# A change to a kernel

A Trainium2 kernel in raw Bass. Each change is traced through the code before it is run; then its result is given, and at the end why.

## The inputs

The reference program's inputs, by name, type and shape:

~~~text
x: float32 [3125, 128]
src: int32 [100000]
dst: int32 [100000]
edge_type_4: int32 [100000]
edge_weight: float32 [100000]
L0_gnn_W1w: float32 [128, 128]
L0_gnn_W1b: float32 [128]
L0_gnn_U1w: float32 [128, 128]
L0_gnn_U1b: float32 [128]
L0_gnn_W2w: float32 [128, 128]
L0_gnn_W2b: float32 [128]
L0_gnn_U2w: float32 [128, 128]
L0_gnn_U2b: float32 [128]
L0_gnn_W3w: float32 [128, 128]
L0_gnn_W3b: float32 [128]
L0_gnn_U3w: float32 [128, 128]
L0_gnn_U3b: float32 [128]
L0_gnn_bn_g: float32 [128]
L0_gnn_bn_b: float32 [128]
L0_gnn_m_w0: float32 [128, 128]
L0_gnn_m_b0: float32 [128]
L0_gnn_m_bng: float32 [128]
L0_gnn_m_bnb: float32 [128]
L0_gnn_m_w1: float32 [128, 128]
L0_gnn_m_b1: float32 [128]
L1_gnn_W: float32 [4, 128, 128]
L1_gnn_attn_src: float32 [4, 4, 32]
L1_gnn_attn_dst: float32 [4, 4, 32]
L1_gnn_bias: float32 [128]
L1_gnn_ln_gamma: float32 [128]
L1_gnn_ln_beta: float32 [128]
L2_gnn_q_w: float32 [128, 128]
L2_gnn_q_b: float32 [128]
L2_gnn_k_w: float32 [128, 128]
L2_gnn_v_w: float32 [128, 128]
L2_gnn_out_w: float32 [128, 128]
L2_gnn_out_b: float32 [128]
L2_gnn_g1: float32 [128]
L2_gnn_b1: float32 [128]
L2_gnn_lin1_w: float32 [512, 128]
L2_gnn_lin1_b: float32 [512]
L2_gnn_lin2_w: float32 [128, 512]
L2_gnn_lin2_b: float32 [128]
L2_gnn_g2: float32 [128]
L2_gnn_b2: float32 [128]
L3_gnn_Wm: float32 [257, 128]
L3_gnn_bm: float32 [128]
L3_gnn_W1: float32 [256, 128]
L3_gnn_b1: float32 [128]
L3_gnn_W2: float32 [128, 128]
L3_gnn_b2: float32 [128]
~~~

## The kernel

This version passes the check below. Parts that the changes do not touch are left out, as marked.

~~~python
from contextlib import ExitStack, contextmanager
import concourse.bass as bass
from concourse import mybir
F32 = mybir.dt.float32
F16 = mybir.dt.float16
BF16 = mybir.dt.bfloat16
I32 = mybir.dt.int32
ALU = mybir.AluOpType
ACT = mybir.ActivationFunctionType
AX = mybir.AxisListType
P = 128
N, D, E = 3125, 128, 100000
# ... lines 13 to 15 left out
HALF = 14
BODY = 2 * HALF
TURNS = 28
# ... lines 19 to 22 left out
RING = 4
# ... lines 24 to 26 left out
GROUP = 3
# ... lines 28 to 33 left out
HOTS = 4
TABS = 4
SLOT = 132
# ... lines 37 to 41 left out
BATCH = FOUND * P
LEAD = 7
assert PLACED % HOTS == 0 and GROUPS % DEEP == 0 and POOLED % TABS == 0 and sum(SIZES) + PER_HALF == HALF and N == 2 * HALF_N + 1
REL, H1, D1 = 4, 4, 32
RH = REL * H1
# ... lines 47 to 68 left out
def spread(ap, axis, shape):
    return ap.unsqueeze(axis).broadcast_to(shape)
def hold(eng, sem, value):
    eng.wait_ge(sem, value)
    eng.nop(nofuse=True)
# ... lines 74 to 76 left out
    def sem(name):
        sems.append(nc.alloc_semaphore(f"{of}_{name}"))
        return sems[-1]
# ... lines 80 to 84 left out
def allocate(nc, ctx):
    m = Memory()
    def sb(name, shape, dt=F32):
        return ctx.enter_context(nc.sbuf_tensor(name, shape, dt))
# ... lines 89 to 121 left out
    m.arena = sb("arena", [P, ARENA])
    m.psum = ctx.enter_context(nc.psum_tensor("psum", [P, 8, 512], F32))
# ... lines 124 to 155 left out
def setup_phase(nc, m, I):
    with phase(nc, "setup_phase") as sem:
        A = Arena(m)
# ... lines 159 to 195 left out
        hot_made = [sem(f"hot_made{h}") for h in range(2)]
# ... lines 197 to 206 left out
        with nc.Block() as block:
            @block.gpsimd
            def _(eng):
# ... lines 210 to 235 left out
                eng.memset(neutral[:, R1 - RH:R1 + D], -BIG).then_inc(const, 1)
# ... lines 237 to 247 left out
            def _(eng):
# ... lines 249 to 260 left out
                eng.dma_start(m.rows2[EP:EP + 1, :], neutral[0:1, R1 - RH - D - H2:R1 - RH + H2]).then_inc(zeroed, 16)
# ... lines 262 to 307 left out
            def _(eng):
# ... lines 309 to 312 left out
                with eng.Fori(0, TURNS) as i:
                    for h in range(2):
                        eng.wait_ge(hot_made[h], 2 * i + 2)
# ... lines 316 to 324 left out
                eng.matmul(ps[:, 5, 0:P], whole.broadcast_to([P, P]), m.ident[:, :], start=True, stop=True).then_inc(whole_done, 1)
# ... lines 326 to 344 left out
            def _(eng):
# ... lines 346 to 364 left out
                with eng.Fori(0, TURNS) as i:
                    for h in range(2):
                        eng.wait_ge(hot_free[h], i + 1)
                        eng.tensor_tensor(hot_lo[h], spread(iota, 1, [P, HALF, P]),
                                          spread(lo[:, bass.ds(i * BODY + h * HALF, HALF)], 2, [P, HALF, P]), ALU.is_equal).then_inc(hot_made[h], 1)
                        eng.tensor_tensor(hot_hi[h], spread(iota[:, 0:NB], 1, [P, HALF, NB]),
                                          spread(hi[:, bass.ds(i * BODY + h * HALF, HALF)], 2, [P, HALF, NB]), ALU.is_equal).then_inc(hot_made[h], 1)
# ... lines 372 to 431 left out
def layer0_edges(nc, m, I):
    with phase(nc, "layer0_edges") as sem:
        A = Arena(m)
# ... lines 435 to 442 left out
        hot = [A(N + 1, dt=BF16)[:, 0:N] for _ in range(HOTS)]
# ... lines 444 to 452 left out
        sums = ps[:, 7, 0:GROUP * SLOT].rearrange("p (k c) -> p k c", c=SLOT)
# ... lines 454 to 459 left out
        weighed = sem("x_weighed")
# ... lines 461 to 463 left out
        hot_made = sem("one_hots_made")
        put = sem("columns_placed")
        ranked = sem("rows_named")
        summed = sem("rows_summed")
# ... lines 468 to 475 left out
        with nc.Block() as block:
            @block.sync
            def _(eng):
# ... lines 479 to 503 left out
                eng.wait_ge(dst_cleared, 16 * (RH // 4))
# ... lines 505 to 525 left out
            def _(eng):
                eng.memset(zeros, 0.0).then_inc(cleared, 1)
                eng.tensor_scalar(order_floor, m.order_w[:, 0:1], 2.5, None, ALU.mult).then_inc(order_set, 1)
                for b in range(DEEP):
                    eng.tensor_copy(xv[b][:, :, D:D + 1], spread(m.order_w[:, 0:1], 1, [P, GROUP, 1])).then_inc(order_set, 1)
                eng.wait_ge(order_set, 1 + DEEP)
                eng.engine_nop().then_inc(passed, POOLED)
                eng.engine_nop().then_inc(carried, 1)
                eng.engine_nop().then_inc(ranked, 1)
                eng.engine_nop().then_inc(eq_made, 1)
# ... lines 536 to 554 left out
                def one_hot(i, n):
                    of, s = (old_marks, placed(n + GROUPS)) if n < 0 else (marks, placed(n))
                    eng.wait_ge(put, i * PLACED + n + 1 + PLACED - HOTS)
                    eng.tensor_scalar(hot[n % HOTS], m.node_ids, of[:, CENTRED, s:s + 1], None, ALU.is_equal).then_inc(hot_made, 1)
                def group(i, g, started):
# ... lines 560 to 569 left out
                    eng.wait_ge(summed, i * GROUPS + g + 1)
                    at, k = grouped(g)[0], len(grouped(g))
                    eng.tensor_tensor(eq[g % DEEP][:, 0:k, :], keys[h][:, at % HALF:at % HALF + k, :],
                                      spread(marks[:, CENTRED, at:at + k], 2, [P, k, P]), ALU.is_equal).then_inc(eq_made, 1)
# ... lines 574 to 583 left out
                def turn(i, started):
# ... lines 585 to 589 left out
                    else:
                        eng.engine_nop().then_inc(staged, 1)
# ... lines 592 to 603 left out
                last = TURNS - 1
# ... lines 605 to 611 left out
            def _(eng):
# ... lines 613 to 615 left out
                eng.nop().then_inc(summed, DEEP)
                eng.nop().then_inc(put, PLACED)
                eng.wait_ge(order_set, 1 + DEEP)
                def place(i, n):
                    eng.wait_ge(hot_made, i * PLACED + n + 1)
# ... lines 621 to 626 left out
                def turn(i, started):
                    for g in range(GROUPS):
                        eng.wait_ge(eq_made, i * GROUPS + g + 2)
                        eng.wait_ge(weighed, i * BODY + grouped(g)[-1] + 2)
# ... lines 631 to 633 left out
                        t.then_inc(summed, 1)
# ... lines 635 to 642 left out
            def _(eng):
                eng.nop().then_inc(weighed, 1)
                eng.nop().then_inc(kept, 1)
                eng.wait_ge(order_set, 1 + DEEP)
                def keep_rows(i, v):
                    i, v = (i - 1, v + GROUPS) if v < 0 else (i, v)
                    k = len(grouped(v))
                    eng.wait_ge(summed, i * GROUPS + v + 1 + DEEP)
                    eng.wait_ge(passed, rows_free(i, v))
                    eng.activation(rows[v][:, 0:k, 0:D + 1], sums[:, 0:k, 0:D + 1], ACT.Copy).then_inc(kept, 1)
# ... lines 653 to 655 left out
                def turn(i, started):
                    eng.wait_ge(weighed, i * BODY + 1)
                    eng.activation(vals, m.val[:, bass.ds(i * BODY, BODY)], ACT.Copy).then_inc(vals_staged, 1)
                    eng.wait_ge(vals_staged, i + 1)
                    for g in range(GROUPS):
                        h, q = g // PER_HALF, g // 2
                        eng.wait_ge(summed, i * GROUPS + g + 1)
                        for k, s in enumerate(grouped(g)):
                            eng.wait_ge(carried, i * BODY + s + 2)
                            eng.activation(xv[g % DEEP][:, k, 0:D], xr[h][:, s % HALF, :], ACT.Copy, scale=vals[:, s:s + 1]).then_inc(weighed, 1)
# ... lines 666 to 669 left out
                        eng.activation(xp[q][:, g % 2, :], xr[h][:, s % HALF, :], ACT.Copy, scale=vals[:, s:s + 1]).then_inc(weighed, 1)
                        if g % 2:
                            eng.wait_ge(weighed, i * BODY + s + 2)
# ... lines 673 to 684 left out
    def __init__(self, eng, sem, start=0):
        self.eng, self.sem, self.n = eng, sem, start
    def put(self, ins):
        ins.then_inc(self.sem, 1)
        self.n += 1
    def wait(self):
        self.eng.wait_ge(self.sem, self.n)
    def then(self, ins):
        self.put(ins)
        self.wait()
# ... lines 695 to 697 left out
    for step in range(len(CHUNKS) + len(stages) - 1):
# ... lines 699 to 701 left out
def layer0_nodes(nc, m, I):
    with phase(nc, "layer0_nodes") as sem:
        A = Arena(m)
# ... lines 705 to 712 left out
        sd_b, scale, shift = A(1), A(1), A(1)
# ... lines 714 to 754 left out
        with nc.Block() as block:
            @block.sync
            def _(eng):
# ... lines 758 to 762 left out
                for b in range(NB):
                    eng.wait_ge(tab_h, b + 1)
                    eng.wait_ge(tab_e, b + 1)
                    eng.dma_start(m.table1.rearrange("(b p r) f -> b p r f", p=P, r=REL)[b], tab[b % TAB_TILES]).then_inc(stored[b % TAB_TILES], 16)
# ... lines 767 to 779 left out
            def _(eng):
# ... lines 781 to 829 left out
                def tables(k):
                    eng.wait_ge(x_k, k + 1)
                    for b in range(*blocks(k)):
# ... lines 833 to 837 left out
                        eng.matmul(ps[:, 6 + b % 2, 0:2 * RH], xb, w_att, start=True, stop=True).then_inc(tab_sum, 1)
# ... lines 839 to 844 left out
            def _(eng):
# ... lines 846 to 863 left out
                for k, (at, n) in enumerate(CHUNKS):
                    eng.activation(hT[:, at:at + n], oT[:, at:at + n], ACT.Relu, bias=shift, scale=scale).then_inc(h_made, 1)
# ... lines 866 to 871 left out
                for k, (at, n) in enumerate(CHUNKS):
                    eng.activation(h2T[:, at:at + n], gT[:, at:at + n], ACT.Relu, bias=shift, scale=scale).then_inc(h2_made, 1)
# ... lines 874 to 889 left out
            def _(eng):
# ... lines 891 to 894 left out
                for k in range(2):
                    v.then(eng.tensor_tensor(fold, m.w_rel[:, :, :].rearrange("p r f -> p (r f)"), attn[:, k, :], ALU.mult))
                    v.then(eng.tensor_reduce(w_att[:, k * RH:(k + 1) * RH], fold.rearrange("p (a d) -> p a d", d=D1), AX.X, ALU.add))
                eng.engine_nop().then_inc(att_made, 1)
                v.then(eng.tensor_tensor(m.xN[:, :, :], m.xN[:, :, :], spread(m.rows[:, ROWS.index("L0_gnn_m_b1"), :], 1, [P, NB, D]), ALU.add))
# ... lines 900 to 912 left out
                def norm(var, root, scaled, g, b):
# ... lines 914 to 917 left out
                    v.then(eng.tensor_tensor(scale, sd_b, c(g), ALU.mult))
                    v.then(eng.tensor_tensor(sd_b, mv_b[:, 0:1], scale, ALU.mult))
# ... lines 920 to 932 left out
                def outputs(k):
# ... lines 934 to 943 left out
                    eng.engine_nop().then_inc(varn, 1)
                def norm_behind(k):
# ... lines 946 to 951 left out
                    eng.engine_nop().then_inc(x_made, 1)
                def scores(k):
                    for b in range(*blocks(k)):
# ... lines 955 to 957 left out
                        sc = ps[:, 6 + b % 2, 0:2 * RH]
                        eng.tensor_copy(tab[b % TAB_TILES][:, :, D:HS], sc[:, 0:RH].rearrange("p (r h) -> p r h", h=H1)).then_inc(tab_e, 1)
                        eng.tensor_copy(ed[:, b, :], sc[:, RH:2 * RH]).then_inc(ed_made, 1)
                in_turns((outputs, None, norm_behind, None, scores))
# ... lines 962 to 964 left out
        self.before = before
# ... lines 966 to 968 left out
COLS = HALF + 1
def maxima_step(eng, step, resets, e, fwd, top, gap):
    n = fwd.shape[1] * COLS
    def flat(t):
        return t.rearrange("p a t -> p (a t)")
    if step == 0:
        return eng.tensor_copy(e[:, :, 0:1], fwd[:, :, HALF:COLS])
    if step == 1:
        return eng.tensor_tensor_scan(flat(fwd), resets[:, 0:n], flat(e), -BIG, ALU.add, ALU.max)
    if step == 2:
        return eng.tensor_tensor_scan(flat(top)[:, ::-1], resets[:, 1:n + 1][:, ::-1], flat(fwd)[:, ::-1], -BIG, ALU.add, ALU.max)
    return eng.scalar_tensor_tensor(out=gap, in0=top, scalar=FLOOR, in1=e, op0=ALU.max, op1=ALU.subtract)
# ... lines 981 to 989 stand in the diff
        states = A(2 * HALF * R1)
# ... lines 991 to 1006 stand in the diff
        all_keeps = [A(RH * COLS) for _ in range(2)]
        resets = [A(RH * COLS + 1) for _ in range(2)]
        hot = [A(HALF, REL) for _ in range(2)]
        idx = [A(HALF, dt=I32) for _ in range(RING)]
        ed_first = A(RH)
        SUM, MAX = REL * D, REL * D + RH
# ... lines 1013 to 1018 stand in the diff
        landed = [sem(f"features_landed{k}") for k in range(RING)]
        stored, rows_free = sem("states_stored"), sem("states_free")
        def nth(i, k):
            return i * RING + k
        def half(i, k):
            return (i + k // RING, k % RING)
        def sums_before(i, k):
            return i * (RING * SUMS1) + (k + 1) * SUMS1
        def weighed_before(i, k):
# ... lines 1028 to 1033 stand in the diff
            return t[:, :, 1:COLS].rearrange("p a t -> p t a")
        with nc.Block() as block:
            @block.sync
            def _(eng):
                for c in range(2):
                    eng.dma_start(ed_all[:, c * T // 2:(c + 1) * T // 2, :], lanes(m.seg_dst)[:, c * T // 2:(c + 1) * T // 2, :]).then_inc(ed_in[c], 16)
                with eng.Fori(0, LOOPS) as i:
                    for k in range(RING):
                        hold(eng, summed, sums_before(i, k) + SUMS1)
                        hold(eng, filled, 2 * nth(i, k) + 4)
                        eng.dma_start(lanes(m.rows1)[:, edges(i, k), :], rows[k % 2]).then_inc(stored, 16)
                        hold(eng, stored, 16 * RING * i + 16 * k + 16)
                        eng.nop().then_inc(rows_free, 1)
            @block.gpsimd
            def _(eng):
                eng.indirect_dma_start(out=ed_first, out_offset=None, in_=m.dst1,
                                       in_offset=bass.IndirectOffsetOnAxis(ap=m.lane_first[:, 0:1], axis=0)).then_inc(ed_first_in, 16)
                with eng.Fori(0, LOOPS) as i:
# ... lines 1052 to 1058 stand in the diff
            @block.scalar
            def _(eng):
                def over_heads(t):
                    return t[:, 0:RH * COLS].rearrange("p (a t) -> p a t", t=COLS)[:, :, 1:COLS]
                def stage_resets(i, k):
                    eng.activation(over_heads(resets[k % 2]), spread(m.reset[:, edges(i, k)], 1, [P, RH, HALF]), ACT.Copy).then_inc(marks, 1)
                def stage_keeps(i, k):
                    eng.activation(over_heads(all_keeps[k % 2]), spread(m.keep[:, edges(i, k)], 1, [P, RH, HALF]), ACT.Copy).then_inc(kept, 1)
                    eng.activation(keeps[k % 2], m.keep[:, edges(i, k)], ACT.Copy).then_inc(kept, 1)
                def fill(k):
                    eng.activation(rows[k % 2][:, :, SUM:MAX], inner(sums[k % 2]), ACT.Copy).then_inc(filled, 1)
                    eng.activation(rows[k % 2][:, :, MAX:R1], inner(top[k]), ACT.Copy).then_inc(filled, 1)
                for k in range(RING):
                    eng.activation(idx[k], m.src_rel[:, k * HALF:(k + 1) * HALF], ACT.Copy).then_inc(staged[k], 1)
                eng.nop().then_inc(masked, RING * MASKED1)
                eng.wait_ge(begun, 8)
                for k in range(2):
                    stage_resets(0, k)
                stage_keeps(0, 0)
                def exponentials(i, k):
                    hold(eng, landed[k], 16 * HALF * (i + 1))
                    eng.activation(idx[k], m.src_rel[:, edges(i, RING + k)], ACT.Copy).then_inc(staged[k], 1)
# ... lines 1081 to 1106 stand in the diff
                eng.wait_ge(summed, sums_before(LOOPS, 0))
                fill(RING - 1)
            @block.vector
            def _(eng):
                f = Steps(eng, begun)
                for h in range(2):
                    f.put(eng.memset(resets[h], -BIG))
                    f.put(eng.memset(all_keeps[h], 0.0))
                    f.put(eng.memset(sums[h], 0.0))
                f.put(eng.memset(fwd, -BIG))
                f.put(eng.memset(top[RING - 1], -BIG))
# ... lines 1118 to 1123 stand in the diff
                    t0, t1 = c * T // 2, (c + 1) * T // 2
                    eng.wait_ge(ed_in[c], 16)
                    if c:
                        eng.wait_ge(ed_steps, RH)
                    for k in range(RH):
                        before = ed_all[:, t0 - 1, k:k + 1] if c else ed_first[:, k:k + 1]
                        eng.tensor_tensor_scan(ed_all[:, t0:t1, k], m.keep[:, t0:t1], ed_all[:, t0:t1, k], before, ALU.mult, ALU.add).then_inc(ed_steps, 1)
                eng.wait_ge(ed_steps, 2 * RH)
                ed4 = ed_all.rearrange("p t (r a) -> p t r a", a=H1)
                eng.tensor_tensor(ed4, ed4, spread(m.other_rel[:, :, :], 3, [P, T, REL, H1]), ALU.add).then_inc(ed_steps, 1)
                eng.wait_ge(ed_steps, 2 * RH + 1)
                f.then(eng.tensor_reduce(ed, ed_all.rearrange("p t (r a) -> p t a r", a=H1), AX.X, ALU.max))
                f.then(eng.memset(rows[1][:, HALF - 1, :], 0.0))
                def score(i, k, step):
                    now = e[:, :, 1:COLS]
                    eng.wait_ge(scored, SCORES1 * nth(i, k) + step + 1)
                    if step == 0:
                        eng.wait_ge(landed[k], 16 * HALF * (i + 1))
                        eng.wait_ge(marks, nth(i, k) + 1)
                        ins = eng.tensor_tensor(score4, feat[k][:, :, D:HS], ed[:, edges(i, k), :], ALU.add)
                    elif step == 1:
                        ins = eng.scalar_tensor_tensor(out=score4, in0=score4, scalar=0.2, in1=score4, op0=ALU.mult, op1=ALU.max)
                    elif step == 2:
                        ins = eng.tensor_tensor(now.rearrange("p (r a) t -> p t r a", a=H1), spread(score4, 2, [P, HALF, REL, H1]),
                                                spread(m.other_rel[:, edges(i, k), :], 3, [P, HALF, REL, H1]), ALU.add)
                    else:
                        ins = maxima_step(eng, step - 3, resets[k % 2], e, fwd, top[k], gap[k % 2])
                    ins.then_inc(scored, 1)
# ... lines 1152 to 1167 stand in the diff
                    row, before = rows[h], rows[1 - h][:, HALF - 1, :]
# ... lines 1169 to 1191 stand in the diff
                    for step in range(SCORES1):
# ... lines 1193 to 1200 stand in the diff
                for k in range(RING):
                    add_up(LOOPS - 1, k, weighs=k + 1 < RING, scores=k + 2 < RING)
                eng.wait_ge(filled, 2 * nth(LOOPS, 0) + 2)
                f.then(eng.tensor_copy(m.lane_end[:, 0:R1], rows[1][:, HALF - 1, :]))
def carry_sums(nc, m, states, chunks, heads):
    with phase(nc, f"carry_sums_{heads}") as sem:
        A = Arena(m)
        W, C, H, DH = chunks * P, chunks, heads, P // heads
        R = W + 2 * C * H
        wide = [A(3, P) for _ in range(C)]
        run = [A(3, P + 1) for _ in range(C)]
        ex = [A(2, P) for _ in range(C)]
        add = [A(2, P) for _ in range(C)]
# ... lines 1214 to 1217 left out
        ps = m.psum
# ... lines 1219 to 1221 left out
        exps_of, exped = sem("exponents"), sem("exponentials")
# ... lines 1223 to 1227 left out
        with nc.Block() as block:
# ... lines 1229 to 1249 left out
            def _(eng):
                for c in range(C):
                    eng.wait_ge(exps_of, c + 1)
                    eng.activation(ex[c], ex[c], ACT.Exp).then_inc(exped, 1)
                eng.wait_ge(merge_of, 1)
                eng.activation(dm, dm, ACT.Exp).then_inc(merge_exp, 1)
            @block.vector
            def _(eng):
                v = Steps(eng, vec)
                end = m.lane_end
                for c in range(C):
                    v.put(eng.tensor_copy(wide[c][:, 0, :], end[:, c * P:(c + 1) * P]))
                    for k in range(2):
                        at = W + k * C * H + c * H
                        v.put(eng.tensor_copy(wide[c][:, 1 + k, :].rearrange("p (a d) -> p a d", d=DH), spread(end[:, at:at + H], 2, [P, H, DH])))
# ... lines 1265 to 1267 left out
                    eng.engine_nop().then_inc(wide_made, 1)
                for c in range(C):
                    eng.wait_ge(turned, c + 1)
                    v.then(eng.tensor_tensor_scan(run[c][:, 2, 1:P + 1], m.whole_neg[:, :], ps[:, c, 2 * P:3 * P], -BIG, ALU.add, ALU.max))
                    v.put(eng.tensor_tensor(ex[c][:, 1, :], ps[:, c, 2 * P:3 * P], run[c][:, 2, 1:P + 1], ALU.subtract))
                    v.then(eng.tensor_tensor(ex[c][:, 0, :], run[c][:, 2, 0:P], m.whole_neg[:, :], ALU.add))
                    v.then(eng.tensor_tensor(ex[c][:, 0, :], ex[c][:, 0, :], run[c][:, 2, 1:P + 1], ALU.subtract))
                    eng.engine_nop().then_inc(exps_of, 1)
                for c in range(C):
                    eng.wait_ge(exped, c + 1)
                    for k in range(2):
                        v.put(eng.tensor_tensor(add[c][:, k, :], ps[:, c, k * P:(k + 1) * P], ex[c][:, 1, :], ALU.mult))
                    v.wait()
                    for k in range(2):
                        v.put(eng.tensor_tensor_scan(run[c][:, k, 1:P + 1], ex[c][:, 0, :], add[c][:, k, :], 0.0, ALU.mult, ALU.add))
                    v.wait()
                    eng.engine_nop().then_inc(run_made, 1)
# ... lines 1285 to 1294 left out
                eng.engine_nop().then_inc(merge_of, 1)
                eng.wait_ge(merge_exp, 1)
                v.put(eng.tensor_tensor(row[:, 0:W].rearrange("p (a d) -> p a d", d=DH), row[:, 0:W].rearrange("p (a d) -> p a d", d=DH),
                                        spread(dm[:, 0, :], 2, [P, C * H, DH]), ALU.mult))
                v.put(eng.tensor_tensor(row[:, W:W + C * H], row[:, W:W + C * H], dm[:, 0, :], ALU.mult))
                for c in range(C):
                    v.put(eng.tensor_tensor(part[:, c * P:(c + 1) * P].rearrange("p (a d) -> p a d", d=DH),
                                            ps[:, 4 + c, 0:P].rearrange("p (a d) -> p a d", d=DH),
                                            spread(dm[:, 1, c * H:(c + 1) * H], 2, [P, H, DH]), ALU.mult))
# ... lines 1304 to 1308 left out
                eng.engine_nop().then_inc(merged, 1)
def layer1_nodes(nc, m, I):
    with phase(nc, "layer1_nodes") as sem:
        A = Arena(m)
        SUM, MAX = REL * D, REL * D + RH
# ... lines 1314 to 1333 left out
        expo, exped = sem("exponents"), sem("exponentials")
# ... lines 1335 to 1340 left out
        with nc.Block() as block:
# ... lines 1342 to 1386 left out
            def _(eng):
                def exponentials(k):
                    b0, b1 = blocks(k)
                    eng.wait_ge(expo, k + 1)
                    eng.activation(fac[:, b0:b1, :], fac[:, b0:b1, :], ACT.Exp).then_inc(exped, 1)
# ... lines 1392 to 1412 left out
            def _(eng):
                v = Steps(eng, vec)
                scale = float(D2) ** -0.5
# ... lines 1416 to 1422 left out
                def moments(n, k):
# ... lines 1424 to 1429 left out
                    eng.engine_nop().then_inc(varn[n], 1)
                def relations(k):
                    b0, b1 = blocks(k)
                    f, d, yk = fac[:, b0:b1, :], den[:, b0:b1, :], y[:, b0:b1, :]
                    eng.wait_ge(exped, k + 1)
# ... lines 1435 to 1456 left out
                def norm_behind(k):
# ... lines 1458 to 1463 left out
                    eng.engine_nop().then_inc(x_made, 1)
                def queries(k):
                    b0, b1 = blocks(k)
                    eng.wait_ge(qkv_sum, k + 1)
                    eng.scalar_tensor_tensor(out=q2[:, b0:b1, :], in0=ps[:, 2 + k % 2, 0:CHUNKS[k][1]].rearrange("p (b f) -> p b f", f=D), scalar=scale,
                                             in1=spread(q_bias, 1, [P, b1 - b0, D]), op0=ALU.mult, op1=ALU.add).then_inc(q_made, 1)
# ... lines 1470 to 1473 left out
def layer2_edges(nc, m, I):
    with phase(nc, "layer2_edges") as sem:
        A = Arena(m)
# ... lines 1477 to 1482 left out
        gap = [A(H2, COLS) for _ in range(2)]
        ex = [A(H2, COLS) for _ in range(2)]
# ... lines 1485 to 1493 left out
        scored, summed = sem("score_steps"), sem("sum_steps")
        exped, filled = sem("exponentials"), sem("state_columns_filled")
# ... lines 1496 to 1504 left out
        def sums_before(i, k):
            return i * (RING * SUMS2) + (k + 1) * SUMS2
        def edges(i, k):
            return bass.ds(i * (RING * HALF) + k * HALF, HALF)
        with nc.Block() as block:
# ... lines 1510 to 1539 left out
            def _(eng):
                def stage_marks(k, at):
                    eng.activation(resets[k % 2][:, 0:H2 * COLS].rearrange("p (a t) -> p a t", t=COLS)[:, :, 1:COLS],
                                   spread(m.reset[:, at], 1, [P, H2, HALF]), ACT.Copy).then_inc(marks, 1)
# ... lines 1544 to 1549 left out
                with eng.Fori(0, LOOPS) as i:
                    for k in range(RING):
# ... lines 1552 to 1555 left out
                        eng.activation(ex[h], gap[h], ACT.Exp, scale=-1.0).then_inc(exped, 1)
# ... lines 1557 to 1560 left out
                        eng.wait_ge(exped, i * RING + k + 1)
                        eng.activation(rows[h][:, :, SUM:MAX], ex[h][:, :, 1:COLS].rearrange("p a t -> p t a"), ACT.Copy).then_inc(filled, 1)
                        eng.activation(rows[h][:, :, MAX:R2], top[h][:, :, 1:COLS].rearrange("p a t -> p t a"), ACT.Copy).then_inc(filled, 1)
            @block.vector
            def _(eng):
# ... lines 1566 to 1572 left out
                for k in range(RING):
                    eng.engine_nop().then_inc(free[k], 1)
                eng.engine_nop().then_inc(rows_free, 2)
                eng.engine_nop().then_inc(carried, 1)
                eng.engine_nop().then_inc(scored, 1)
                eng.engine_nop().then_inc(summed, SUMS2)
                eng.wait_ge(q_first, 16)
                def half(i, k):
                    return (i + k // RING, k % RING)
# ... lines 1582 to 1599 left out
                def add_up(i, k, scores=True, carries=True):
# ... lines 1601 to 1603 left out
                    eng.wait_ge(exped, i * RING + k + 1)
# ... lines 1605 to 1635 left out
def layer2_nodes(nc, m, I):
    with phase(nc, "layer2_nodes") as sem:
        A = Arena(m)
# ... lines 1639 to 1647 left out
        ex = A(2, NB * H2)
# ... lines 1649 to 1651 left out
        sd_b, scale, shift = A(1), A(1), A(1)
# ... lines 1653 to 1666 left out
        expo, exped = sem("exponents"), sem("exponentials")
# ... lines 1668 to 1677 left out
        with nc.Block() as block:
# ... lines 1679 to 1755 left out
            def _(eng):
                def exponentials(k):
                    b0, b1 = blocks(k)
                    eng.wait_ge(expo, k + 1)
                    eng.activation(ex[:, :, b0 * H2:b1 * H2], ex[:, :, b0 * H2:b1 * H2], ACT.Exp).then_inc(exped, 1)
# ... lines 1761 to 1768 left out
                for k, (at, n) in enumerate(CHUNKS):
                    eng.activation(bT[:, at:at + n], sT[:, at:at + n], ACT.Identity, bias=shift, scale=scale).then_inc(b_made, 1)
# ... lines 1771 to 1779 left out
                for k, (at, n) in enumerate(CHUNKS):
                    eng.activation(sT[:, at:at + n], sT[:, at:at + n], ACT.Identity, bias=shift, scale=scale).then_inc(b2_made, 1)
# ... lines 1782 to 1797 left out
            def _(eng):
# ... lines 1799 to 1806 left out
                def exponents(k):
# ... lines 1808 to 1813 left out
                    eng.engine_nop().then_inc(expo, 1)
                def values(k):
                    b0, b1 = blocks(k)
                    d, a, own_values = den[:, b0:b1, :], aN[:, b0:b1, :], kvn[:, b0:b1, D:2 * D]
                    eng.wait_ge(exped, k + 1)
# ... lines 1819 to 1830 left out
                def sums(k):
# ... lines 1832 to 1864 left out
                def outputs(k):
# ... lines 1866 to 1875 left out
                    eng.engine_nop().then_inc(varn, 1)
                def norm_behind(k):
# ... lines 1878 to 1883 left out
                    eng.engine_nop().then_inc(x_made, 1)
# ... lines 1885 to 1887 left out
def layer3_edges(nc, m, I):
    with phase(nc, "layer3_edges") as sem:
        A = Arena(m)
        feat = [A(HALF, D) for _ in range(2)]
# ... lines 1892 to 1896 left out
        hot = [A(BATCH, dt=BF16) for _ in range(NB)]
# ... lines 1898 to 1910 left out
        keys_in, hot_made, hot_used = sem("keys_landed"), sem("one_hots_made"), sem("one_hots_used")
# ... lines 1912 to 1914 left out
        summed, weighed, scanned = sem("messages_summed"), sem("found_messages_made"), sem("maxima_made")
# ... lines 1916 to 1919 left out
        with nc.Block() as block:
# ... lines 1921 to 1958 left out
            def _(eng):
# ... lines 1960 to 1971 left out
                def scale(i, h, n):
                    eng.wait_ge(summed, 2 * i + h + 1)
# ... lines 1974 to 1994 left out
            def _(eng):
# ... lines 1996 to 1998 left out
                with eng.Fori(1, TURNS) as i:
                    for b in range(NB):
                        eng.wait_ge(hot_made, i * NB - NB + min(b + LEAD, NB))
# ... lines 2002 to 2007 left out
                    eng.wait_ge(weighed, i * FOUND - FOUND + 1)
# ... lines 2009 to 2012 left out
            def _(eng):
                f = Steps(eng, begun)
                f.then(eng.memset(rows[1][:, HALF - 1, :], -BIG))
                eng.engine_nop().then_inc(weighed, 1)
                eng.engine_nop().then_inc(scanned, 1)
                eng.engine_nop().then_inc(summed, 1)
# ... lines 2019 to 2026 left out
                def one_hot(k, b):
                    eng.wait_ge(keys_in, 16 * k)
                    eng.wait_ge(hot_used, k * NB - NB + b + 1)
                    eng.tensor_scalar(hot[b], keys, block_ids[:, b:b + 1], None, ALU.is_equal).then_inc(hot_made, 1)
# ... lines 2031 to 2036 left out
                def half(i, h, n, before, hots):
                    eng.wait_ge(landed[h], 16 * before)
                    eng.wait_ge(scaled, 2 * i + h + 1)
                    eng.wait_ge(scanned, i * BODY + h * HALF + 1)
                    eng.tensor_tensor(msg[:, 0:n, :], feat[h][:, 0:n, :], scaled_w[:, 0:n, :], ALU.add).then_inc(summed, 1)
                    if n < HALF:
                        eng.wait_ge(turned, i + 1)
                    for j in range(n, HALF):
                        s = h * HALF + j
                        eng.scalar_tensor_tensor(out=msg[:, j, :], in0=m.edge_w[:, :], scalar=vals[:, s:s + 1],
                                                 in1=rows_found[:, j - n, :], op0=ALU.mult, op1=ALU.add).then_inc(weighed, 1)
                    eng.wait_ge(summed, 2 * i + h + 2)
                    for j in range(HALF):
                        s = h * HALF + j
                        eng.wait_ge(scanned, i * BODY + s + 1)
                        if j == 0 and not (isinstance(i, int) and i == 0):
                            eng.wait_ge(stored[h], 16 * i)
                        if j == n:
                            eng.wait_ge(weighed, i * FOUND + 1)
                        eng.scalar_tensor_tensor(out=rows[h][:, j, :], in0=rows[h][:, j - 1, :] if j else rows[1 - h][:, HALF - 1, :],
                                                 scalar=resets[:, s:s + 1], in1=msg[:, j, :], op0=ALU.add, op1=ALU.max).then_inc(scanned, 1)
                        if j < len(hots):
                            one_hot(*hots[j])
# ... lines 2060 to 2069 left out
                last = TURNS - 1
# ... lines 2071 to 2075 left out
def layer3_nodes(nc, m, I, result):
    with phase(nc, "layer3_nodes") as sem:
        A = Arena(m)
# ... lines 2079 to 2098 left out
        with nc.Block() as block:
# ... lines 2100 to 2155 left out
            def _(eng):
# ... lines 2157 to 2165 left out
                def root(k):
                    first, last = blocks(k)
                    eng.wait_ge(varn, k + 1)
                    eng.activation(sd_n[:, first:last], mv_n[:, first:last, 1], ACT.Sqrt, bias=m.eps[:, 0:1]).then_inc(rootn, 1)
                in_turns((turned, relu, None, root))
            @block.vector
            def _(eng):
# ... lines 2173 to 2176 left out
                eng.engine_nop().then_inc(l_made, 1)
# ... lines 2178 to 2180 left out
                for k in range(NCH):
                    b0, b1 = blocks(k)
                    eng.wait_ge(d_sum, k + 1)
                    eng.tensor_tensor(own[:, b0:b1, :], ps[:, 2 + k % 2, 0:CHUNKS[k][1]].rearrange("p (b f) -> p b f", f=D),
                                      spread(r("L3_gnn_bm"), 1, [P, b1 - b0, D]), ALU.add).then_inc(d_made, 1)
                eng.wait_ge(d_made, NCH)
                v.then(eng.tensor_tensor(m.xN[:, :, :], m.xN[:, :, :], spread(r("L3_gnn_b2"), 1, [P, NB, D]), ALU.add))
                def aggregate(k):
# ... lines 2189 to 2192 left out
                    eng.tensor_tensor(a, a, spread(m.has[:, b0:b1], 2, [P, b1 - b0, D]), ALU.mult).then_inc(a_made, 1)
                def outputs(k):
# ... lines 2195 to 2204 left out
                    eng.engine_nop().then_inc(varn, 1)
                def norm(k):
# ... lines 2207 to 2212 left out
                    eng.engine_nop().then_inc(x_made, 1)
# ... lines 2214 to 2242 left out
    arrays, I, outs = {}, {}, []
# ... lines 2244 to 2246 left out
        I[name] = nc.dram_tensor(f"in_{name}_dram", a.shape, _mybir.dt.from_np(a.dtype), kind="ExternalInput").ap()
# ... lines 2248 to 2254 left out
~~~

## The check

Each version is built for the chip and then run in the instruction-level simulator with its race detector on. The run must end, and the outputs must be finite and agree with the reference within bounds. A version can fail by a data race, a semaphore race, a deadlock, NaN or inf, wrong values, a read of memory that it has not written, or a refusal by the build. The simulator fills memory that was never written with NaN and refuses most reads of bytes that still belong to an earlier tile.

## Change 1, to the kernel above

~~~diff
--- before.py
+++ after.py
@@ -981,9 +981,13 @@
 SCORES1 = 3 + 4
 OLD1 = 3
 SUMS1 = OLD1 + HALF
-BY_DVE = 9
-MASKED1 = REL * HALF - BY_DVE
-WEIGHED1 = 3
+BY_DVE = 3
+BY_ACT = HALF - BY_DVE
+SPREAD_AHEAD = 2
+BANKS = 8
+MASKED1 = REL * BY_ACT
+WEIGHED1 = 2
+assert RING * HALF % BANKS == 0 and SCORES1 + WEIGHED1 <= BY_ACT - SPREAD_AHEAD
 def layer1_edges(nc, m, I):
     with phase(nc, "layer1_edges") as sem:
         A = Arena(m)
@@ -991,16 +995,15 @@
         rows = [states[:, h * HALF * R1:(h + 1) * HALF * R1].rearrange("p (t f) -> p t f", f=R1) for h in range(2)]
         ed_all = states[:, 0:T * RH].rearrange("p (t f) -> p t f", f=RH)
         ed = A(T, H1)
-        apart = A(HALF, REL * D)
         feat = [A(HALF, HS) for _ in range(RING - 1)]
         W = HALF * HS
         feat.append(m.xT[:, 0:W].rearrange("p (t f) -> p t f", f=HS))
         e, fwd, *top = ([m.xT[:, W + k * RH * COLS:W + (k + 1) * RH * COLS].rearrange("p (a t) -> p a t", t=COLS) for k in range(5)]
                         + [A(RH, COLS)])
         gap = [A(RH, COLS) for _ in range(2)]
-        ex = [A(RH, COLS) for _ in range(2)]
+        ex = [A(RH, COLS) for _ in range(RING)]
         sums = [A(RH, COLS) for _ in range(2)]
-        weight = A(HALF, H1)
+        weight = A(BY_ACT, H1)
         score4 = A(HALF, H1)
         old = m.lane_end[:, 0:REL * D]
         keeps = [A(HALF) for _ in range(2)]
@@ -1013,6 +1016,7 @@
         ed_in, ed_first_in = [sem(f"dst_scores_landed{c}") for c in range(2)], sem("first_scores_landed")
         begun, ed_steps = sem("buffers_begun"), sem("dst_scores_steps")
         scored, weighed, summed = sem("score_steps"), sem("weight_steps"), sem("sum_steps")
+        spread_out = sem("columns_spread")
         exped, hot_made, masked, filled = sem("exponentials"), sem("relations_staged"), sem("features_apart"), sem("state_columns_filled")
         marks, kept = sem("resets_staged"), sem("keeps_staged")
         staged = [sem(f"indices_staged{k}") for k in range(RING)]
@@ -1028,6 +1032,10 @@
             return i * (RING * WEIGHED1) + (RING + k) * WEIGHED1
         def masked_before(i, k):
             return i * (RING * MASKED1) + (RING + k) * MASKED1
+        def spread_before(i, k):
+            return i * (RING * BY_DVE) + (RING + k) * BY_DVE
+        def apart(k, t):
+            return m.psum[:, (k * HALF + t) % BANKS, :]
         def edges(i, k):
             return bass.ds(i * (RING * HALF) + k * HALF, HALF)
         def inner(t):
@@ -1052,7 +1060,7 @@
                     for k in range(RING):
                         hold(eng, staged[k], i + 1)
                         hold(eng, masked, masked_before(i, k) - (RING - 1) * MASKED1)
-                        hold(eng, weighed, weighed_before(i, k) - (RING - 1) * WEIGHED1)
+                        hold(eng, spread_out, spread_before(i, k) - (RING - 1) * BY_DVE)
                         for j in range(HALF):
                             eng.indirect_dma_start(out=feat[k][:, j, :], out_offset=None, in_=m.table1,
                                                    in_offset=bass.IndirectOffsetOnAxis(ap=idx[k][:, j:j + 1], axis=0)).then_inc(landed[k], 16)
@@ -1081,26 +1089,26 @@
                     hold(eng, scored, SCORES1 * nth(i, k) + SCORES1 + 1)
                     hold(eng, masked, masked_before(i, k) - MASKED1)
                     eng.activation(hot[k % 2], m.other_rel[:, edges(i, k), :], ACT.Relu, bias=m.ones[:, 0:1]).then_inc(hot_made, 1)
-                    eng.activation(ex[k % 2], gap[k % 2], ACT.Exp, scale=-1.0).then_inc(exped, 1)
+                    eng.activation(ex[k], gap[k % 2], ACT.Exp, scale=-1.0).then_inc(exped, 1)
                     stage_resets(*half(i, k + 2))
-                def set_apart(i, k, ts):
-                    for t in ts:
-                        eng.wait_ge(summed, sums_before(i, k) - SUMS1 + OLD1 + t + 1)
-                        for r in range(REL - (t < BY_DVE)):
-                            eng.activation(apart[:, t, r * D:(r + 1) * D], feat[k][:, t, 0:D], ACT.Copy, scale=hot[k % 2][:, t, r:r + 1]).then_inc(masked, 1)
+                def set_apart(i, k):
+                    for t in range(BY_ACT):
+                        eng.wait_ge(summed, sums_before(i, k) + (t - BANKS + 1 + OLD1 if t >= BANKS else t - BANKS + HALF + 1 + OLD1 - SUMS1))
+                        for r in range(REL):
+                            eng.activation(apart(k, t)[:, r * D:(r + 1) * D], feat[k][:, t, 0:D], ACT.Copy, scale=hot[k % 2][:, t, r:r + 1]).then_inc(masked, 1)
                 def turn(i, last):
                     for k in range(RING):
                         eng.wait_ge(hot_made, nth(i, k) + 1)
-                        eng.wait_ge(weighed, weighed_before(i, k) + 2)
-                        set_apart(i, k, range(HALF // 2))
-                        if k + 1 < RING or not last:
-                            exponentials(*half(i, k + 1))
-                        set_apart(i, k, range(HALF // 2, HALF))
+                        eng.wait_ge(weighed, weighed_before(i, k) + WEIGHED1)
+                        set_apart(i, k)
+                        if k + 2 < RING or not last:
+                            exponentials(*half(i, k + 2))
                         hold(eng, summed, sums_before(i, k))
                         stage_keeps(*half(i, k + 1))
                         eng.wait_ge(rows_free, nth(i, k) + 1)
                         fill((k - 1) % RING)
-                exponentials(0, 0)
+                for k in range(2):
+                    exponentials(0, k)
                 with eng.Fori(0, LOOPS - 1) as i:
                     turn(i, False)
                 turn(LOOPS - 1, True)
@@ -1118,6 +1126,7 @@
                 eng.engine_nop().then_inc(rows_free, 3)
                 eng.engine_nop().then_inc(scored, 1)
                 eng.engine_nop().then_inc(weighed, RING * WEIGHED1)
+                eng.engine_nop().then_inc(spread_out, RING * BY_DVE)
                 eng.engine_nop().then_inc(summed, SUMS1)
                 eng.wait_ge(ed_first_in, 16)
                 for c in range(2):
@@ -1152,16 +1161,16 @@
                 def weigh(i, k, step):
                     if step == 0:
                         eng.wait_ge(exped, nth(i, k) + 1)
-                        eng.tensor_reduce(weight, ex[k % 2][:, :, 1:COLS].rearrange("p (r a) t -> p t a r", a=H1), AX.X, ALU.add).then_inc(weighed, 1)
-                    elif step > 1:
-                        eng.wait_ge(weighed, weighed_before(i, k) + step)
-                        eng.wait_ge(hot_made, nth(i, k) + 1)
-                        eng.tensor_tensor(apart[:, 0:BY_DVE, (REL - 1) * D:], feat[k][:, 0:BY_DVE, 0:D],
-                                          hot[k % 2][:, 0:BY_DVE, REL - 1:REL].broadcast_to([P, BY_DVE, D]), ALU.mult).then_inc(weighed, 1)
+                        eng.tensor_reduce(weight, ex[k][:, :, 1:1 + BY_ACT].rearrange("p (r a) t -> p t a r", a=H1), AX.X, ALU.add).then_inc(weighed, 1)
                     else:
                         eng.wait_ge(weighed, weighed_before(i, k) + 1)
-                        by_head = feat[k][:, :, 0:D].rearrange("p t (a d) -> p t a d", d=D1)
-                        eng.tensor_tensor(by_head, by_head, spread(weight, 3, [P, HALF, H1, D1]), ALU.mult).then_inc(weighed, 1)
+                        by_head = feat[k][:, 0:BY_ACT, 0:D].rearrange("p t (a d) -> p t a d", d=D1)
+                        eng.tensor_tensor(by_head, by_head, spread(weight, 3, [P, BY_ACT, H1, D1]), ALU.mult).then_inc(weighed, 1)
+                def spread_column(i, k, t):
+                    by_head = feat[k][:, t, 0:D].rearrange("p (a d) -> p a d", d=D1)
+                    by_weight = ex[k][:, :, 1 + t].rearrange("p (r a) -> p r a", a=H1)
+                    eng.tensor_tensor(apart(k, t).rearrange("p (r a d) -> p r a d", a=H1, d=D1), spread(by_head, 1, [P, REL, H1, D1]),
+                                      spread(by_weight, 3, [P, REL, H1, D1]), ALU.mult).then_inc(spread_out, 1)
                 def add_up(i, k, weighs=True, scores=True):
                     v = LoopSteps(eng, summed, sums_before(i, k))
                     h = k % 2
@@ -1169,23 +1178,24 @@
                     eng.wait_ge(rows_free, nth(i, k) + 2)
                     eng.wait_ge(kept, 2 * nth(i, k) + 2)
                     v.put(eng.tensor_tensor(old.rearrange("p (a d) -> p a d", d=D1), before[:, 0:SUM].rearrange("p (a d) -> p a d", d=D1),
-                                            ex[h][:, :, 0:1].broadcast_to([P, RH, D1]), ALU.mult))
+                                            ex[k][:, :, 0:1].broadcast_to([P, RH, D1]), ALU.mult))
                     v.wait()
-                    v.then(eng.tensor_tensor(ex[h][:, :, 0], ex[h][:, :, 0], sums[1 - h][:, :, HALF], ALU.mult))
-                    v.put(eng.tensor_tensor_scan(sums[h].rearrange("p a t -> p (a t)"), all_keeps[h], ex[h].rearrange("p a t -> p (a t)"), 0.0, ALU.mult, ALU.add))
+                    v.then(eng.tensor_tensor(ex[k][:, :, 0], ex[k][:, :, 0], sums[1 - h][:, :, HALF], ALU.mult))
+                    v.put(eng.tensor_tensor_scan(sums[h].rearrange("p a t -> p (a t)"), all_keeps[h], ex[k].rearrange("p a t -> p (a t)"), 0.0, ALU.mult, ALU.add))
                     for j in range(HALF):
-                        eng.wait_ge(masked, masked_before(i, k) + REL * (j + 1) - min(j + 1, BY_DVE))
-                        if j == 0:
-                            eng.wait_ge(weighed, weighed_before(i, k) + WEIGHED1)
+                        if j < BY_ACT:
+                            eng.wait_ge(masked, masked_before(i, k) + REL * (j + 1))
+                        else:
+                            eng.wait_ge(spread_out, spread_before(i, k) + j + 1 - BY_ACT)
                         v.wait()
                         v.put(eng.scalar_tensor_tensor(out=row[:, j, 0:SUM], in0=row[:, j - 1, 0:SUM] if j else old, scalar=keeps[h][:, j:j + 1],
-                                                       in1=apart[:, j, :], op0=ALU.mult, op1=ALU.add))
+                                                       in1=apart(k, j), op0=ALU.mult, op1=ALU.add))
                         if scores and j < SCORES1:
                             score(*half(i, k + 2), j)
-                        if weighs and j == BY_DVE:
-                            weigh(*half(i, k + 1), 2)
-                        if scores and j >= HALF - 2:
-                            weigh(*half(i, k + 2), j - (HALF - 2))
+                        if weighs and SCORES1 <= j < SCORES1 + WEIGHED1:
+                            weigh(*half(i, k + 1), j - SCORES1)
+                        if BY_ACT <= j + SPREAD_AHEAD < HALF:
+                            spread_column(i, k, j + SPREAD_AHEAD)
                     v.wait()
                     assert v.n == SUMS1
                 for k in range(2):
@@ -1193,8 +1203,6 @@
                         score(0, k, step)
                 for step in range(WEIGHED1):
                     weigh(0, 0, step)
-                for step in range(2):
-                    weigh(0, 1, step)
                 with eng.Fori(0, LOOPS - 1) as i:
                     for k in range(RING):
                         add_up(i, k)
~~~

### Trace

1. Diff hunks in order.
 - Constants: BY_DVE 3, BY_ACT 11, MASKED1 44, WEIGHED1 2, SPREAD_AHEAD 2, BANKS 8, and an assert.
 - Buffers: SBUF `apart` removed, `ex` four deep, `weight` cut to 11 columns.
 - New semaphore `spread_out`; helpers `spread_before` and `apart(k, t)`, a PSUM bank.
 - Gather: the hold on `weighed` becomes one on `spread_out`.
 - Scalar: `exponentials` writes `ex[k]`; `set_apart` writes banks for t = 0..10; the turn now calls `exponentials` for k+2; the prologue calls two.
 - Vector: initial `spread_out` increment, two-step `weigh`, new `spread_column`, `add_up` reads `ex[k]` and `apart(k, j)`, and `weigh` moves from j = 9, 12, 13 to j = 7, 8.
 - Vector prologue: `weigh(0, 1, ...)` removed.

2. Constants. RING*HALF = 56 is a multiple of 8, and SCORES1 + WEIGHED1 = 9 <= 11 - 2 = 9, so the assert holds. MASKED1 = 4*11 = 44 equals the activations per `set_apart`. SUMS1 = 17 equals 2 + 1 + 14 puts in `add_up`, as the assert there demands. Space: `apart` frees 14*512 floats and two extra `ex` cost 2*16*15, so the arena shrinks.

3. Operand legality. `apart(k, t)` is 512 fp32, exactly one 2 KiB bank. ScalarE and VectorE write it in fp32, which the Trainium skill (PSUM) permits. The `scalar_tensor_tensor` has one PSUM input, `apart(k, j)`; `row`, `old` and `keeps` are SBUF. `spread_column` takes two SBUF inputs starting at partition 0. These are legal.

4. Can ScalarE and VectorE meet in one bank? The bank is (14k + t) % 8, so its previous user is eight columns back. For t = 8 the wait is `sums_before + 1 + OLD1` = +4, which is column 0 summed. For t = 0 it is `sums_before - 17 + 3 + 7`, column 6 of the preceding half. For t = 7 it gives column 13. On half 0, t = 0 needs 10 against the initial 17.
 VectorE writes columns 11, 12, 13 at j = 9, 10, 11, into the banks of columns 3, 4, 5, already summed by its own waits. ScalarE reaches those banks again at next-half t = 5, 6, 7, after columns 11, 12, 13 are summed. VectorE reads column j only after `masked_before + 4(j + 1)`, or after `spread_out` for j >= 11. Closed on every bank.

5. Gather refill. With n the running half, `masked_before - 3*44` means halves through n-4 are set apart, and `spread_out` similarly means their three columns were read. The removed `weighed` hold is covered because `set_apart` waits `weighed_before + WEIGHED1`, and that chain also follows the scores. Closed.

6. `ex[k]`. `exponentials` of half n+2 overwrites the buffer of half n-2. It follows `set_apart` t = 10 of half n, which waits for column 2 of `add_up(n)`; all of `add_up(n-2)` precedes that. `spread_column` needs exp of its half: `weigh` step 0 waited `exped` >= n+1 on the same queue during the preceding half. For `gap[k % 2]`, score step 6 of half m follows the `exped` wait for m-2 made by `weigh(m-2)`. Closed.

7. Progress. ScalarE half n needs `weighed` from `add_up(n-1)` at j = 8 and, for exp of n+2, scores placed at j < 7 of `add_up(n)`, whose columns 0..6 it has already set apart. `hold(masked, masked_before - MASKED1)` for half n+2 asks for half n, complete by then. `add_up(n)` needs `kept` >= 2n+2, staged in ScalarE half n-1. The prologue exps need 3*44 and 4*44 = 176, given by the initial nop. On the last turn k = 0, 1 call exp for halves 2 and 3, the final ones. No cycle appears.

8. Which waits left with the moved `weigh`? The old text had, under `if scores and j >= HALF - 2:`, `weigh(*half(i, k + 2), j - (HALF - 2))`, whose step 0 is `eng.wait_ge(exped, nth(i, k) + 1)` for half n+2. In the old ScalarE program exp of n+2 was issued in the middle of turn n+1, hence after the `fill` that ends turn n. So the end of `add_up(n)` was also ordered behind that `fill`. The new `weigh(n+1)` at j = 7 waits for an exp issued in turn n-1 or in the prologue. Does anything depended on that lost order?

9. `fill((k - 1) % RING)` in ScalarE turn n fills half n-1: it reads `sums[(n-1) % 2]` and `top`. The scan of `add_up(n+1)` then rewrites that same `sums` buffer. The surviving guard is `eng.wait_ge(rows_free, nth(i, k) + 2)`. The start value is 3 (`then_inc(rows_free, 3)`), and the store of half s raises it to 4 + s. `add_up(n+1)` waits for n+3, which is the store of half n-1, itself behind `hold(eng, filled, 2 * nth(i, k) + 4)`.
 - Middle trip, `add_up(2)`: needs 4, the store of half 0, which needs `filled` 4, that is the fills of turns 0 and 1. Ordered.
 - First trip, `add_up(1)`: needs 3, already the starting value. No store precedes it.

10. Half 1 in detail. ScalarE turn 0 ends: `set_apart(0)`, `exponentials(0, 2)`, `stage_keeps(0, 1)` bringing `kept` to 4, a wait on `rows_free` 1, then `fill(3)`, which reads `inner(sums[1])`. VectorE `add_up(0, 1)`: `rows_free` 3 met at once; `kept` 4 met by instructions before the fill; `old` product; product on `ex[1]`; then the scan writing all of `sums[1]`, since h = 1.
 Could another wait cover it? `masked` for half 1 would, as those activations follow the fill, but it is tested at j = 0, after the scan was issued. `exped` 3 is for exp issued before the fill and is waited at j = 7 of this half. In `add_up(0, 0)` the latest waits are `masked` column 10 and `exped` 2, both before the fill. `filled` is waited by VectorE only at the end. `landed` and `marks` for half 2 are earlier too. Nothing orders the fill's read of `sums[1]` against the scan's write.

11. Correction to scope: `top[3]` is rewritten by score of half 3 in `add_up(0, 1)`, after `masked` of half 1, so that part stays ordered. Row columns differ: the fill writes from SUM onward and the sums write 0:SUM. Only `sums[1]` is exposed.

12. Weighing. The PSUM rotation was the riskiest new access and closes by step 4. The unordered pair on `sums[1]` in half 1 depends on no branch; it exists on every run and a race detector is on, though by timing the fill would probably read first. No earlier fault was found, and no deadlock or build refusal is visible. The forecast is a data race between ScalarE's first `fill` and VectorE's second-half scan.

Verdict before the run: it fails with a data race (chance of passing: 10 in 100).

### Result

The version failed with a data race.

~~~text
RaceCondition: Single-core race (core 0)
WRITE(arena) without proper synchronization with prior op READ(arena) which is Activation instruction #1512, but this WRITE is only synchronized with Activation instructions through #1511.
Prior Instruction I-4013 : ACT Activation wait:S[layer1_edges_states_free]>=R[Activation_tmp_3869] out=[dt.float32@arena_set+8128:[[35040, 128], [544, 14], [1, 16]]] in=[dt.float32@arena_set+25833:[[35040, 128], [1, 14], [15, 16]], 0, 1, 0] func=ActivationFunctionType.Copy  update:S[layer1_edges_state_columns_filled]++1
Current Instruction I-4986 : DVE TensorScalarPtr wait:S[layer1_edges_sum_steps]>=R[DVE_tmp_4983] out=[dt.float32@arena_set+25832:[[35040, 128], [1, 240]]] in=[dt.float32@arena_set+26440:[[35040, 128], [1, 240]], 0, dt.float32@arena_set+24872:[[35040, 128], [1, 240]]] op0=AluOpType.mult reverse0=False op1=AluOpType.add reverse1=False apply_transpose=False is_tensor_scalar_addr=False is_scalar_tensor_tensor=True is_tensor_tensor_scan=True negate_second_output=False  update:S[layer1_edges_sum_steps]++1
~~~

## Trying a fix

Steps 9 and 10 found it. Activation #1512, I-4013, is turn 0's `fill(3)` reading `sums[1]` at arena offset 25833; I-4986 is the 240-element scan rewriting 25832. A repair owes `add_up` a wait on `filled`, at twice the half's number.

~~~diff
--- before.py
+++ after.py
@@ -1178,4 +1178,5 @@
                     eng.wait_ge(rows_free, nth(i, k) + 2)
                     eng.wait_ge(kept, 2 * nth(i, k) + 2)
+                    eng.wait_ge(filled, 2 * nth(i, k))
                     v.put(eng.tensor_tensor(old.rearrange("p (a d) -> p a d", d=D1), before[:, 0:SUM].rearrange("p (a d) -> p a d", d=D1),
                                             ex[k][:, :, 0:1].broadcast_to([P, RH, D1]), ALU.mult))
~~~

Each ScalarE turn adds 2 to `filled`, so half 1 waits for 2, both copies of `fill(3)`, before its scan. Half 0 waits for 0, and from half 2 on `rows_free` already implies the count. The risk is a cycle, but the fill of turn n-1 needs only sums and scores of `add_up(n-1)` or earlier. Later increments follow the counted ones on ScalarE. A fault hidden behind the first race is the remaining doubt. Chance of passing: 90 in 100.

The patched version passed the check.

The pass confirms that the scan of half 1 is ordered behind `fill(3)` (the patched version was not run on a chip), and the patch cures the fault. From half 2 on the wait repeats `rows_free`. It gives up the overlap of half 1's two products with that fill; a wait just before the scan would keep it. The forecast says "needs only sums and scores", but the fill also waits for `rows_free`, and the instructions ahead of it in its turn wait for `weighed` and `landed` as well; none of these closes a cycle.

## Why change 1 failed

The deciding rule, an unordered read and write of one SBUF range, comes from the message. In the kernel before the change, `weigh` of half 2 at j = 12 of half 0 waited for `exped` 3, an exponential issued in turn 1, after that fill. On a chip the racing value looks dead: turn 2's `fill(1)` overwrites those columns before half 1's store, so the code points to the checker alone (not run on a chip).

The trace in hindsight. Steps 8 to 10 decided it and hold: the lost `exped` order, the `rows_free` start of 3, and the unordered pair. Step 11's scope also holds, as `top[3]` is rewritten after half 1's `masked` wait. The patched version's pass agrees with steps 4 to 7 in the simulator: no PSUM conflict or deadlock was reported. The trace did not ask whether the value read by turn 0's fill is ever used.

To carry over. When a change moves a consumer's wait to an earlier increment of the same in-order engine, or moves the counted instruction earlier in that engine's program, list the later instructions of that engine which the old wait also covered, and test the first trip, where preset semaphore values satisfy the remaining guards.
